# A change to a kernel

A Trainium2 kernel in raw Bass. Each change is traced through the code before it is run; then its result is given, and at the end why.

## The inputs

The reference program's inputs, by name, type and shape:

~~~text
x: float32 [8, 64, 256, 4]
x_txt: int32 [8, 77]
L0_tok_Wq_w: float32 [64, 64]
L0_tok_Wq_b: float32 [64]
L0_tok_Wk_w: float32 [64, 64]
L0_tok_Wk_b: float32 [64]
L0_tok_Wv_w: float32 [64, 64]
L0_tok_Wv_b: float32 [64]
L0_tok_w_bias: float32 [256, 256]
L0_tok_out_w: float32 [256, 256]
L0_tok_out_b: float32 [256]
L0_tok_ln_g: float32 [256]
L0_tok_ln_b: float32 [256]
L0_tok_local_mask: bool [256, 256]
L0_txt_emb_table: float32 [50257, 64]
L0_txt_conv_w: float32 [3, 64, 64]
L0_txt_conv_b: float32 [64]
L0_txt_spos0: float32 [64, 64]
L0_txt_spos1: float32 [64, 64]
L0_attn_q_proj_weight: float32 [256, 256]
L0_attn_k_proj_weight: float32 [256, 256]
L0_attn_v_proj_weight: float32 [256, 256]
L0_attn_o_proj_weight: float32 [256, 256]
L0_ffn_w_gate: int32 [768, 256]
L0_ffn_w_up: int32 [768, 256]
L0_ffn_w_down: int32 [256, 768]
~~~

## The kernel

This version passes the check below. Parts that the changes do not touch are left out, as marked.

~~~python
from contextlib import ExitStack
import numpy as np
import concourse.bass as bass
from concourse import mybir
B, F, L, H4, D = 8, 64, 256, 4, 64
MODEL = H4 * F
T = 77
S = L + T
HEADS, HD = 16, 16
HIDDEN = 768
P = 128
TILES = [(0, P), (P, P), (2 * P, T)]
KEND = [P, 2 * P, S]
QW = [S, S - P, T]
QOFF = [0, S, 2 * S - P]
PW = sum(QW)
CH = MODEL // P
HC = HIDDEN // P
SB = -(-S // 32)
EPS = 1e-5
STK_PARTS = 6
RUNS_Q = [(0, 3), (0, 2), (0, 1)]
RUNS_K = [(0, 3), (1, 2), (2, 1)]
STK = HD * STK_PARTS
MASKED = -1e30
LAST = B - 1
PAIRS = B // 2 - 1
PE_MAX_ORDER = ("r2 x0 r3 q0 o0 o1 r4 o2 r5 q1 r6 q2 r7 r8 q3 m0 d0 r9 d1 r10 d2 r11 v0 r12 v1 r13 v2 m1 f0").split()
ACT_MAX_ORDER = "x0 q0 q1 m0 q2 w0 q3 v0 v1 v2 m1 f0".split()
DVE_MAX_ORDER = "r2 r3 r4 o0 o1 r5 q0 o2 w0 r6 m0 q1 r7 r8 q2 r9 q3 r10 r11 d0 d1 r12 d2 r13 m1 f0".split()
POOL_MAX_ORDER = "w0 q0 q1 q2 q3".split()
PE_ORDER = "s0 s1 g0 u0 s2 w0 g1 u1 s3 g2 s4 u2 w1 g3 s5 u3 s6 g4 w2 u4 s7 g5 u5 r0 r1 w3".split()
ACT_ORDER = "s0 s1 t0 s2 h0 t1 s3 h1 t2 a0 s4 h2 t3 s5 a1 h3 s6 t4 a2 h4 s7 t5 h5".split()
DVE_ORDER = "a0 h0 n0 h1 h2 n1 h3 h4 n2 h5 r0 r1 n3".split()
POOL_ORDER = "s0 s1 a0 s2 h0 s3 h1 s4 h2 s5 h3 s6 p0 h4 s7 h5 p1".split()
HSCALE = 2.0 ** -4
ARENA = 13706
MIX_AVG, MIX_NORM = 5, 7
LN_STEPS = 8
HH = HEADS // 2
SM = [unit for h in (0, HH)
      for unit in [(0, h, HH, 4), (1, h, 4, 2), (1, h + 4, 4, 2)] + [(2, h + 2 * i, 2, 1) for i in range(4)]]
SMH = len(SM) // 2
def build(nc, x_mix, x_flat, tokens, pos, wkv, wq, bq, bk, bv, wbt, maskt, outw, rows3,
          emb, convw, spos, wqkv_t, wo_t, rmask, wgu, wd, out):
    f32, bf16, f16 = mybir.dt.float32, mybir.dt.bfloat16, mybir.dt.float16
    i32, u8 = mybir.dt.int32, mybir.dt.uint8
    ALU, ACT, AX = mybir.AluOpType, mybir.ActivationFunctionType, mybir.AxisListType
    ctx = ExitStack()
    with ctx:
        def sb(name, shape, dt=f32):
            return ctx.enter_context(nc.sbuf_tensor(name, shape, dt))
        def sem(name):
            return ctx.enter_context(nc.semaphore(name))
# ... lines 55 to 62 left out
        def carver():
            at = [0]
            def take(*dims, dt=f32, rows=P):
                words = int(np.prod(dims)) // (1 if dt == f32 else 2)
                part = arena[0:rows, at[0]:at[0] + words]
                at[0] += words
                assert at[0] <= ARENA
                part = part if dt == f32 else part.bitcast(dt)
                names = "abcd"[:len(dims)]
                return part.rearrange(f"p ({' '.join(names)}) -> p {' '.join(names)}", **dict(zip(names, dims)))
            return take
        early, late = carver(), carver()
# ... lines 75 to 83 left out
        selT = early(2, B // 2, T)
        wkv_sb = early(4 * F)
        wq_sb = early(P)
        bq_sb, bqh, bk_sb, ebk, ebk2, bv_sb, bvh = (early(1) for _ in range(7))
        wb_sb = early(2, L)
        wbm = early(2, L)
        ew = early(2, L)
        outw_sb = early(CH, MODEL)
        rows_sb = early(3, MODEL)
        xs = early(2, L)
        xf = early(2, MODEL)
        xfb = early(2, MODEL)
        ekv = early(2, 2, MODEL)
        tq = early(CH, L)
        sg = early(CH, L)
        rden = early(CH, L)
        yr = early(CH, L)
        yT = early(CH, L)
        hpre = early(2, MODEL)
# ... lines 103 to 125 left out
        QS, KS = ([x[:, :].rearrange("p (h t) -> p h t", h=HEADS) for x in xs2] for xs2 in (qstack, kstack))
        V = [sb(f"V{p}", [P, 3, HEADS, 32])[:, :, :, :] for p in range(2)]
# ... lines 128 to 135 left out
        OT = sb("OT", [P, 2, S])
# ... lines 137 to 157 left out
            .rearrange("p (c n) -> p c n", c=HC)
        bank = [ctx.enter_context(nc.psum_tensor(f"bank{i}", [P, 1024], f32)) for i in range(4)]
        half = [bank[0], bank[1]]
        PB = [bank[2][:, 0:512], bank[2][:, 512:1024]]
        TAIL = [(PB[0], PB[1]), (bank[0][:, 0:512], bank[0][:, 512:1024])]
        OB, MB = bank[3][:, 0:512], bank[3][:, 512:1024]
        TAIL_DOWN = [x[:, 0:MODEL] for x in (MB, OB, bank[1])]
        qk_dram = [nc.dram_tensor(f"qk_parts{p}", [2, CH, 3, P, S], bf16).ap() for p in range(2)]
        m_dram = [nc.dram_tensor(f"max_rows{p}", [2 * HH, S], bf16).ap() for p in range(2)]
        names = """loaded_tok loaded_text loaded_mixw loaded_outw loaded_wb loaded_rows loaded_attw loaded_ffw consts_ready gathered
        text_dve text_tr text_act text_mm ffw_cast mix_consts ew_ready
        x_loaded xf_loaded xfb_ready den_ready hn_ready kv_mm q_mm ek_ready tq_ready ekv_ready sg_ready nd_mm
        mixout_mm mix_avg mix_norm mix_rstd att_rstd ffn_rstd hg_ready resid_ready packed
        att_ln xt_tr xt_copied qk_mm part1 rest_ready part2 part3 v_mm v_copied stack_ones
        parts_stored stacked0 stacked1 row_max_mm row_max maxima_ready mt_tr mt_copied m_stored m_loaded0 m_loaded1
        st_mm exp_done selected pv_mm norm_steps normed oproj_mm attn_added
        ffn_ln att_applied ffn_applied fxt_tr fx_hi fx_lo gate_mm up_mm tanh_done a_ready h_ready h_hi h_lo down_mm final_ready
        out_stored held_pool held_dve held_sync held_act""".split()
        s = {n: sem(n) for n in names}
        block = ctx.enter_context(nc.Block())
        def since(n, k):
            return not isinstance(n, int) or n >= k
        def before(n, k):
            return not isinstance(n, int) or n < k
        def prep_banks(n):
            return PB if since(n, 1) else [PB[1], MB]
        @block.sync
        def _(sp):
            def load(dst, src, name):
                sp.dma_start(dst, src).then_inc(s[name], 16)
            def load_x(n):
                load(xs[:, :, :], x_mix[bass.ds(n, 1)].rearrange("a p h l -> (a p) h l"), "x_loaded")
            load_x(0)
            load(wkv_sb[:, :], wkv, "loaded_mixw")
            for dst, src in ((bk_sb, bk), (bq_sb, bq), (bv_sb, bv)):
                load(dst[:, :], src, "loaded_mixw")
            load(outw_sb[:, :, :], outw, "loaded_outw")
            load(rows_sb[:, :, :], rows3, "loaded_rows")
            weights = [[(wqkv_sb[:, :, :, :], wqkv_t, "loaded_attw"), (wo_sb[:, :, :], wo_t, "loaded_attw"),
                        (row_mask[:, :], rmask, "loaded_attw")],
                       [(stage_gu[:, 0], wgu[:, 0], "loaded_ffw")], [(stage_gu[:, 1], wgu[:, 1], "loaded_ffw")],
                       [(stage_d, wd, "loaded_ffw")]]
            def next_batch(n):
                sp.wait_ge(s["q_mm"], n)
                load_x(n)
            for n in range(1, 5):
                next_batch(n)
                for dst, src, name in weights[n - 1]:
                    load(dst, src, name)
            next_batch(5)
            next_batch(6)
            def store_parts(n, par):
                for part in range(3):
                    sp.wait_ge(s[f"part{part + 1}"], 4 * n + 4)
                    for qk, slot in enumerate((part, 2 - part)):
                        sp.dma_start(qk_dram[par][qk, :, slot].rearrange("c p t -> p c t"),
                                     parts[:, part, 2 * qk:2 * qk + 2, :]).then_inc(s["parts_stored"], 16)
            def load_stacks(n, par, reused=True):
                sp.wait_ge(s["parts_stored"], 96 * (n + 1))
                sp.sem_inc(s["held_sync"], 1)
                if reused:
                    sp.wait_ge(s["st_mm"], 16 * (n - 1))
                for qk, (dst, runs) in enumerate([(qstack[par], RUNS_Q), (kstack[par], RUNS_K)]):
                    rows = qk_dram[par][qk].rearrange("c r (i h) t -> (r i) c (h t)", i=HD)
                    r = 0
                    for first, count in runs:
                        sp.dma_start(dst[HD * r:HD * (r + count), :].rearrange("p (c w) -> p c w", c=CH),
                                     rows[HD * first:HD * (first + count)]).then_inc(s[f"stacked{par}"], 16)
                        r += count
            def max_rows(n, par, hf):
                sp.wait_ge(s["mt_copied"], 2 * n + hf + 1)
                sp.dma_start(m_dram[hf], mT[hf][:, :]).then_inc(s["m_stored"], 16)
                sp.wait_ge(s["m_stored"], 16 * (2 * n + hf + 1))
                sp.dma_start(QS[par][STK:STK + 2, HH * hf:HH * hf + HH, :],
                             m_dram[hf].rearrange("(r h) t -> r h t", r=2)).then_inc(s[f"m_loaded{hf}"], 16)
            def store_out(n):
                sp.wait_ge(s["final_ready"], 3 * n + 3)
                sp.sem_inc(s["held_sync"], 1)
                for dst, src in ((out[bass.ds(n, 1), 0:L, :].rearrange("a (t p) m -> p (a t) m", p=P),
                                  ost[:, 0:2, :]),
                                 (out[bass.ds(n, 1), L:S, :].rearrange("a p m -> (a p) m"), ost[0:T, 2, :])):
                    sp.dma_start(dst, src).then_inc(s["out_stored"], 16)
            def step(n, par):
                max_rows(n, par, 0)
                if before(n, LAST):
                    store_parts(n + 1, 1 - par)
                if since(n, 2):
                    store_out(n - 2)
                max_rows(n, par, 1)
                if before(n, LAST):
                    load_stacks(n + 1, 1 - par, since(n, 1))
            store_parts(0, 0)
            next_batch(LAST)
            load_stacks(0, 0, False)
            step(0, 0)
            step(1, 1)
            with sp.Fori(1, PAIRS) as i:
                step(2 * i, 0)
                step(2 * i + 1, 1)
            step(B - 2, 0)
            step(LAST, 1)
            store_out(B - 2)
            store_out(B - 1)
            sp.wait_ge(s["out_stored"], 32 * B)
            for hf in range(2):
                sp.wait_ge(s[f"m_loaded{hf}"], 16 * B)
        @block.gpsimd
        def _(pool):
            g = nc.gpsimd
            pool.dma_start(tok_sb[:, :], tokens).then_inc(s["loaded_tok"], 16)
            def load_xf(n):
                pool.dma_start(xf[:, :, :], x_flat[bass.ds(n, 1)].rearrange("a p t m -> (a p) t m")) \
                    .then_inc(s["xf_loaded"], 16)
            g.memset(ident[:, :], 0.0).then_inc(s["consts_ready"], 1)
            g.memset(identb[:, :], 0.0).then_inc(s["consts_ready"], 1)
            g.memset(causal[:, :], 0.0).then_inc(s["consts_ready"], 1)
            g.memset(nhalf[:, :], -0.5).then_inc(s["consts_ready"], 1)
            g.memset(one[:, :], 1.0).then_inc(s["consts_ready"], 1)
            pool.wait_ge(s["consts_ready"], 5)
            for m in (ident, identb):
                g.affine_select(out=m[:, :], in_=m[:, :], compare_op=ALU.not_equal, fill=1.0, base=0,
                                pattern=[[-1, P]], channel_multiplier=1).then_inc(s["consts_ready"], 1)
            g.affine_select(out=causal[:, :], in_=causal[:, :], compare_op=ALU.is_ge, fill=MASKED, base=0,
                            pattern=[[-1, P]], channel_multiplier=1).then_inc(s["consts_ready"], 1)
            pool.wait_ge(s["loaded_tok"], 16)
            for n in range(B):
                g.indirect_dma_start(emb_sb[:, n, :], None, emb,
                                     bass.IndirectOffsetOnAxis(tok_sb[:, n:n + 1], 0)) \
                    .then_inc(s["gathered"], 16)
            load_xf(0)
            for p in range(2):
# ... lines 289 to 293 left out
            for p in range(2):
                for b in range(2):
                    g.memset(V[p].rearrange("p t (c b j) w -> p t c b j w", b=2, j=4)[:, :, :, b, :, HD * (1 - b)],
                             1.0).then_inc(s["stack_ones"], 1)
            pool.wait_ge(s["loaded_rows"], 16)
            bias_row, gain_row, shift_row = (rows_sb[:, r:r + 1, :].to_broadcast([P, 2, MODEL]) for r in range(3))
            def residual_in(n):
                pool.wait_ge(s["xf_loaded"], 16 * (n + 1))
                if since(n, 1):
                    pool.wait_ge(s["mix_norm"], MIX_NORM * (n - 1) + 1)
                g.tensor_tensor(xfb[:, :, :], xf[:, :, :], bias_row, ALU.add).then_inc(s["xfb_ready"], 1)
                if before(n, LAST):
                    pool.wait_ge(s["xfb_ready"], n + 1)
                    pool.sem_inc(s["held_pool"], 1)
                    load_xf(n + 1)
            def inverse_root(n, counted, count, dst, src, done):
                pool.wait_ge(s[counted], count)
                g.tensor_tensor(dst[:, :], src[:, :], nhalf[:, 0:src.shape[1]], ALU.pow).then_inc(s[done], 1)
            def norm_scales(n, ln, nm, ve, rs, nb, rstd, steps=LN_STEPS):
                inverse_root(n, ln, steps * (n + 1), rs, ve, rstd)
                pool.wait_ge(s[rstd], 2 * n + 1)
                g.tensor_tensor(nb[:, :], nm[:, :], rs[:, :], ALU.mult).then_inc(s[rstd], 1)
            def mix_scales(n):
                norm_scales(n, "mix_norm", nm_m, ve_m, rs_m, nb_m, "mix_rstd", MIX_NORM)
            def gain(n):
                pool.wait_ge(s["hn_ready"], 2 * (n + 1))
                g.tensor_tensor(hg[:, :, :], hn[:, :, :], gain_row, ALU.mult).then_inc(s["hg_ready"], 1)
                pool.wait_ge(s["hg_ready"], n + 1)
                g.tensor_tensor(resid[:, bass.ds(n, 1), 0:2, :].rearrange("p a t m -> p (a t) m"), hg[:, :, :],
                                shift_row, ALU.add).then_inc(s["resid_ready"], 1)
            def att_inverse_root(n):
                norm_scales(n, "att_ln", nm_a, ve_a, rs_a, nb_a, "att_rstd")
            def third_part(n, c):
                pool.wait_ge(s["part2"], 4 * n + c + 1)
                g.tensor_tensor(parts[:, 2, c, :], rest[:, c, :], parts[:, 1, c, :], ALU.subtract) \
                    .then_inc(s["part3"], 1)
# ... lines 330 to 337 left out
            def pack(n, c):
                pool.wait_ge(s["normed"], 4 * n + 2 * c + 2)
                if since(n, 1) and c == 0:
                    pool.wait_ge(s["oproj_mm"], 3 * n)
                g.tensor_tensor(OT[:, c, :], oh[:, 2 * c, :], oh[:, 2 * c + 1, :], ALU.add) \
                    .then_inc(s["packed"], 1)
            def low_half(n, c):
                pool.wait_ge(s["h_hi"], HC * n + c + 1)
                g.tensor_tensor(hTl[:, c, :], hh[:, c % 2, :], hTh[:, c, :], ALU.subtract) \
                    .then_inc(s["h_lo"], 1)
            def ffn_inverse_root(n):
                norm_scales(n, "ffn_ln", nm_f, ve_f, rs_f, nb_f, "ffn_rstd")
            residual_in(0)
            residual_in(1)
            mix_scales(0)
            def mix_step(n):
                gain(n - 2)
                residual_in(n)
                mix_scales(n - 1)
            mix_step(2)
            att_inverse_root(0)
            mix_step(3)
            mix_step(4)
            for c in range(4):
                third_part(0, c)
            for n in range(5, B):
                mix_step(n)
            gain(LAST - 1)
            att_inverse_root(1)
            mix_scales(LAST)
            gain(LAST)
            def step(n):
                for item in POOL_MAX_ORDER:
                    kind, k = item[0], int(item[1])
                    if kind == "w" and since(n, 1):
                        ffn_inverse_root(n - 1)
                    elif kind == "q" and before(n, LAST):
                        if k == 0:
                            pool.wait_ge(s["parts_stored"], 96 * (n + 1))
                        third_part(n + 1, k)
                for item in POOL_ORDER:
                    kind, k = item[0], int(item[1])
                    if kind == "s":
                        keep_past(n, k)
                    elif kind == "p":
                        pack(n, k)
                    elif kind == "a" and before(n, LAST - 1):
                        att_inverse_root(n + 2)
                    elif kind == "h" and since(n, 1):
                        low_half(n - 1, k)
# ... lines 388 to 397 left out
        def _(act):
            a = nc.scalar
            act.dma_start(wq_sb[:, :], wq).then_inc(s["loaded_mixw"], 16)
            act.dma_start(wb_sb[:, :, :], wbt).then_inc(s["loaded_wb"], 16)
            act.dma_start(mask_sb[:, :, :], maskt).then_inc(s["loaded_wb"], 16)
            act.dma_start(pos_sb[:, :], pos).then_inc(s["loaded_text"], 16)
            act.dma_start(conv_sb[:, :, :], convw).then_inc(s["loaded_text"], 16)
            for b in range(2):
                act.dma_start(spos_sb[F * b:F * b + F, :, :], spos).then_inc(s["loaded_text"], 16)
            act.wait_ge(s["loaded_mixw"], 80)
            a.activation(ebk[:, :], bk_sb[:, :], ACT.Exp).then_inc(s["ew_ready"], 1)
            a.mul(bqh[:, :], bq_sb[:, :], 0.5).then_inc(s["ew_ready"], 1)
            act.wait_ge(s["mix_consts"], 1)
            a.activation(ew[:, :, :], wbm[:, :, :], ACT.Exp).then_inc(s["ew_ready"], 1)
            act.wait_ge(s["ew_ready"], 3)
            a.mul(ebk2[:, :], ebk[:, :], 2.0).then_inc(s["ew_ready"], 1)
            def key_exps(n):
                for t in range(2):
                    act.wait_ge(s["kv_mm"], 2 * n + t + 1)
                    if since(n, 1) and t == 0:
                        act.wait_ge(s["nd_mm"], 2 * n)
                    kv = half[0][:, 512 * t:512 * t + 512].rearrange("p (h w) -> p h w", h=2)
                    a.activation(ekv[:, t, 1, :].rearrange("p (h w) -> p h w", h=2), kv[:, :, 0:P], ACT.Exp) \
                        .then_inc(s["ek_ready"], 1)
            def query_gate(n):
                act.wait_ge(s["q_mm"], n + 1)
                if since(n, 1):
                    act.wait_ge(s["sg_ready"], n)
                a.activation(tq[:, :, :], PB[0].rearrange("p (c l) -> p c l", c=CH), ACT.Tanh, scale=0.5,
                             bias=bqh[:, 0:1]).then_inc(s["tq_ready"], 1)
                act.wait_ge(s["tq_ready"], n + 1)
                if since(n, 1):
                    act.wait_ge(s["mix_avg"], MIX_AVG * n)
                a.activation(sg[:, :, :], tq[:, :, :], ACT.Identity, bias=one[:, 0:1]).then_inc(s["sg_ready"], 1)
            def denominators(n):
                for c in range(CH):
                    act.wait_ge(s["nd_mm"], 2 * n + c + 1)
                    if since(n, 1) and c == 0:
                        act.wait_ge(s["mix_avg"], MIX_AVG * n)
                    a.activation(rden[:, c, :], half[1][:, 512 * c + L:512 * c + 2 * L], ACT.Copy,
                                 scale=ebk2[:, 0:1]).then_inc(s["den_ready"], 1)
            def mix_apply(n):
                act.wait_ge(s["mix_rstd"], 2 * (n + 1))
                if since(n, 1):
                    act.wait_ge(s["hg_ready"], n)
                for t in range(2):
                    a.activation(hn[:, t, :], hpre[:, t, :], ACT.Identity, bias=nb_m[:, t:t + 1],
                                 scale=rs_m[:, t:t + 1]).then_inc(s["hn_ready"], 1)
            def mix_step(n):
                denominators(n)
                key_exps(n + 1)
                if since(n, 2):
                    mix_apply(n - 2)
                query_gate(n + 1)
            act.wait_ge(s["consts_ready"], 8)
            def cast_ffn_weights(k):
                act.wait_ge(s["loaded_ffw"], 48)
                dst, src = ((wgu_sb[:, 0], stage_gu[:, 0]), (wgu_sb[:, 1], stage_gu[:, 1]), (wd_sb[:, :, :], stage_d))[k]
                a.copy(dst, src).then_inc(s["ffw_cast"], 1)
# ... lines 457 to 463 left out
            def xt_copy(n):
                act.wait_ge(s["xt_tr"], n + 1)
                if since(n, 1):
                    act.wait_ge(s["v_mm"], 3 * n)
                for c in range(CH):
                    a.copy(xlnT[:, c, :], prep_banks(n)[c][:, 0:S]).then_inc(s["xt_copied"], 1)
            def first_parts(n, c):
                act.wait_ge(s["qk_mm"], 4 * n + c + 1)
                if since(n, 1) and c == 0:
                    act.wait_ge(s["parts_stored"], 96 * n)
                a.copy(parts[:, 0, c, :], prep_banks(n)[c % 2][:, 0:S]).then_inc(s["part1"], 1)
            def second_parts(n, c):
                act.wait_ge(s["rest_ready"], 4 * n + c + 1)
                a.copy(parts[:, 1, c, :], rest[:, c, :]).then_inc(s["part2"], 1)
            def v_copy(n, par, t):
                r = TILES[t][1]
                act.wait_ge(s["v_mm"], 3 * n + t + 1)
                if since(n, 2) and t == 0:
                    act.wait_ge(s["pv_mm"], 4 * (n - 1))
                for b in range(2):
                    a.copy(V[par].rearrange("p t (c b j) w -> p t c b j w", b=2, j=4)
                           [0:r, t, :, b, :, HD * b:HD * b + HD],
                           prep_banks(n)[t % 2][0:r, 0:MODEL].rearrange("p (c b j w) -> p c b j w", c=2, b=2, j=4)[:, :, b]) \
                        .then_inc(s["v_copied"], 1)
            def chunk(n, c):
                first_parts(n, c)
                second_parts(n, c)
            def mt_copy(n, hf):
                act.wait_ge(s["mt_tr"], 2 * n + hf + 1)
                if since(n, 1):
                    act.wait_ge(s["m_stored"], 16 * (2 * n + hf - 1))
                a.copy(mT[hf][:, :], OB[0:2 * HH, :].bitcast(bf16)[:, 0:S]).then_inc(s["mt_copied"], 1)
            def norm_apply(n, tiles, rs, nb, rstd, applied, dst):
                act.wait_ge(s[rstd], 2 * n + 2)
                act.sem_inc(s["held_act"], 1)
                for t in tiles:
                    a.activation(dst[:, t, :], resid[:, bass.ds(n, 1), t, :].rearrange("p a m -> p (a m)"),
                                 ACT.Identity, bias=nb[:, t:t + 1], scale=rs[:, t:t + 1]).then_inc(s[applied], 1)
            def att_apply(n, tiles=range(3)):
                if since(n, 1):
                    act.wait_ge(s["xt_tr"], n)
                norm_apply(n, tiles, rs_a, nb_a, "att_rstd", "att_applied", xln)
            def ffn_apply(n):
                if since(n, 1):
                    act.wait_ge(s["fxt_tr"], n)
                norm_apply(n, range(3), rs_f, nb_f, "ffn_rstd", "ffn_applied", xlnf)
# ... lines 510 to 518 left out
            def fx_high(n):
                act.wait_ge(s["fxt_tr"], n + 1)
                if since(n, 1):
                    act.wait_ge(s["up_mm"], HC * n)
                a.copy(xfh[:, :, :], bank[2][:, :].rearrange("p (c w) -> p c w", c=2)[:, :, 0:S]) \
                    .then_inc(s["fx_hi"], 1)
            def gate_tanh(n, c, src=PB[0]):
                act.wait_ge(s["gate_mm"], HC * n + c + 1)
                if since(n, 1) or c >= 2:
                    act.wait_ge(s["a_ready"], HC * n + c - 1)
                a.activation(tg[:, c % 2, :], src[:, 0:S], ACT.Tanh, scale=0.5 / 127.0).then_inc(s["tanh_done"], 1)
            def h_high(n, c):
                act.wait_ge(s["h_ready"], HC * n + c + 1)
                if since(n, 1) and c == 0:
                    act.wait_ge(s["down_mm"], 3 * n)
                a.copy(hTh[:, c, :], hh[:, c % 2, :]).then_inc(s["h_hi"], 1)
            def step(n, par):
                for item in ACT_MAX_ORDER:
                    kind, k = item[0], int(item[1])
                    if kind == "m":
                        mt_copy(n, k)
                    elif kind in "xqv" and before(n, LAST):
                        if kind == "x":
                            xt_copy(n + 1)
                        elif kind == "q":
                            chunk(n + 1, k)
                        else:
                            v_copy(n + 1, 1 - par, k)
                    elif kind in "wf" and since(n, 1):
                        (ffn_apply if kind == "w" else fx_high)(n - 1)
                for item in ACT_ORDER:
                    kind, k = item[0], int(item[1])
                    if kind == "s":
                        exps(n, k)
                    elif kind == "a" and before(n, LAST - 1):
                        att_apply(n + 2, (k,))
                    elif kind in "th" and since(n, 1):
                        (gate_tanh if kind == "t" else h_high)(n - 1, k)
# ... lines 557 to 571 left out
            act.wait_ge(s["stack_ones"], 8)
            denominators(6)
            v_copy(0, 0, 0)
            key_exps(7)
            v_copy(0, 0, 1)
            mix_apply(4)
            v_copy(0, 0, 2)
            query_gate(7)
            cast_ffn_weights(0)
            denominators(7)
            mix_apply(5)
            cast_ffn_weights(1)
            cast_ffn_weights(2)
            mix_apply(6)
            att_apply(1)
            mix_apply(7)
            act.wait_ge(s["ffw_cast"], 3)
            step(0, 0)
            step(1, 1)
            with act.Fori(1, PAIRS) as i:
                step(2 * i, 0)
                step(2 * i + 1, 1)
            step(B - 2, 0)
            step(LAST, 1)
# ... lines 596 to 603 left out
        def _(dve):
# ... lines 605 to 607 left out
            v.memset(xcT[F:F + 1, :, :], 1.0).then_inc(s["text_dve"], 1)
            dve.wait_ge(s["loaded_wb"], 32)
            v.tensor_tensor(wbm[:, :, :], wb_sb[:, :, :], mask_sb[:, :, :], ALU.mult).then_inc(s["mix_consts"], 1)
            xe = resid[0:T, :, 2, 0:F]
            x1 = resid[0:T, :, 2, 2 * F:3 * F]
            def text_embed():
                dve.wait_ge(s["loaded_text"], 64)
                dve.wait_ge(s["gathered"], 16 * B)
                dve.wait_ge(s["text_dve"], 3)
                v.scalar_tensor_tensor(out=xe, in0=emb_sb[:, :, :], scalar=float(F) ** 0.5,
                                       in1=pos_sb[:, :].unsqueeze(1).to_broadcast([T, B, F]),
                                       op0=ALU.mult, op1=ALU.add).then_inc(s["text_dve"], 1)
            def text_columns():
                dve.wait_ge(s["text_tr"], 1)
                for k, b in enumerate((PB[1], MB)):
                    v.tensor_copy(xcT[0:F, 4 * k:4 * k + 4, 2:T + 2],
                                  b[0:F, 0:4 * T].rearrange("p (b t) -> p b t", b=4)) \
                        .then_inc(s["text_dve"], 1)
            def text_softmax_in():
                dve.wait_ge(s["text_mm"], 1)
                v.tensor_copy(x1, PB[1][0:T, :].rearrange("p (n f) -> p n f", n=B)).then_inc(s["text_dve"], 1)
                dve.wait_ge(s["text_dve"], 7)
                v.tensor_reduce(smx[:, 0, :], xe, axis=AX.X, op=ALU.max).then_inc(s["text_dve"], 1)
# ... lines 631 to 645 left out
            def text_selectors():
                for k, b in enumerate((PB[1], MB)):
                    dve.wait_ge(s["text_tr"], 2 + k)
                    v.tensor_copy(selT[:, k, :, :], b[:, 0:4 * T].rearrange("p (b t) -> p b t", b=4)) \
                        .then_inc(s["text_dve"], 1)
            def text_positions():
                for odd, bank_ in enumerate((PB[1], MB)):
                    dve.wait_ge(s["text_mm"], 2 + odd)
                    v.tensor_copy(resid[0:T, :, 2, :].rearrange("p (m o) (k w f) -> p o k m w f", o=2, k=2, w=2)
                                  [:, odd, :, :, 1, :],
                                  bank_[0:T, :].rearrange("p (k m f) -> p k m f", k=2, m=B // 2)) \
                        .then_inc(s["text_dve"], 1)
            def mix_kv(n, t):
                dve.wait_ge(s["ek_ready"], 2 * n + t + 1)
                kv = half[0][:, 512 * t:512 * t + 512].rearrange("p (h w) -> p h w", h=2)
                v.tensor_tensor(ekv[:, t, 0, :].rearrange("p (h w) -> p h w", h=2),
                                ekv[:, t, 1, :].rearrange("p (h w) -> p h w", h=2), kv[:, :, P:2 * P],
                                ALU.mult).then_inc(s["ekv_ready"], 1)
            def mix_divide(n, c):
                dve.wait_ge(s["den_ready"], 2 * n + c + 1)
                v.reciprocal(rden[:, c, :], rden[:, c, :]).then_inc(s["mix_avg"], 1)
            def mix_average(n, c):
                dve.wait_ge(s["mix_avg"], MIX_AVG * n + 2 * c + 1)
                v.scalar_tensor_tensor(out=yr[:, c, :], in0=rden[:, c, :], scalar=ebk[:, 0:1],
                                       in1=half[1][:, 512 * c:512 * c + L],
                                       op0=ALU.mult, op1=ALU.mult).then_inc(s["mix_avg"], 1)
            def mix_gate(n):
                dve.wait_ge(s["mix_avg"], MIX_AVG * n + 4)
                dve.wait_ge(s["sg_ready"], n + 1)
                if since(n, 1):
                    dve.wait_ge(s["mixout_mm"], n)
                v.scalar_tensor_tensor(out=yT[:, :, :], in0=yr[:, :, :], scalar=bvh[:, 0:1], in1=sg[:, :, :],
                                       op0=ALU.add, op1=ALU.mult).then_inc(s["mix_avg"], 1)
            def mix_norm(n):
                dve.wait_ge(s["mixout_mm"], n + 1)
                dve.wait_ge(s["xfb_ready"], n + 1)
                if since(n, 1):
                    dve.wait_ge(s["hn_ready"], 2 * n)
                v.tensor_tensor(hpre[:, :, :], OB.rearrange("p (t m) -> p t m", t=2), xfb[:, :, :], ALU.add) \
                    .then_inc(s["mix_norm"], 1)
                dve.wait_ge(s["mix_norm"], MIX_NORM * n + 1)
                for t in range(2):
                    v.bn_stats(st_m[:, t, :], hpre[:, t, :]).then_inc(s["mix_norm"], 1)
                dve.wait_ge(s["mix_norm"], MIX_NORM * n + 3)
                dve.sem_inc(s["held_dve"], 1)
                for t in range(2):
                    v.bn_aggr(mv_m[:, t, :], st_m[:, t, :]).then_inc(s["mix_norm"], 1)
                dve.wait_ge(s["mix_norm"], MIX_NORM * n + 5)
                v.tensor_scalar(nm_m[:, :], mv_m[:, :, 0], -1.0, None, ALU.mult).then_inc(s["mix_norm"], 1)
                v.tensor_scalar(ve_m[:, :], mv_m[:, :, 1], EPS, None, ALU.add).then_inc(s["mix_norm"], 1)
            dve.wait_ge(s["loaded_mixw"], 80)
            v.tensor_scalar(bvh[:, :], bv_sb[:, :], 0.5, None, ALU.mult).then_inc(s["mix_consts"], 1)
            v.memset(mx[:, :, :], 0.0).then_inc(s["mix_consts"], 1)
            v.memset(MB[:, S:32 * SB], 1.0).then_inc(s["mix_consts"], 1)
            dve.wait_ge(s["mix_consts"], 4)
            dve.wait_ge(s["ew_ready"], 4)
            def mix_step(n, text_first=None, text_last=None):
                for c in range(CH):
                    mix_divide(n, c)
                    if before(n, LAST):
                        mix_kv(n + 1, c)
                    mix_average(n, c)
                mix_gate(n)
                if text_first:
                    text_first()
                if since(n, 1):
                    mix_norm(n - 1)
                if text_last:
                    text_last()
# ... lines 715 to 721 left out
            def norm_stats(n, name, stats, mv, nm, ve):
# ... lines 723 to 732 left out
                v.tensor_scalar(ve[:, :], mv[:, :, 1], EPS, None, ALU.add).then_inc(s[name], 1)
            def att_stats(n):
                dve.wait_ge(s["resid_ready"], n + 1)
                dve.sem_inc(s["held_dve"], 1)
                if since(n, 1):
                    dve.wait_ge(s["att_applied"], 3 * n)
                dve.sem_inc(s["held_dve"], 1)
                norm_stats(n, "att_ln", st_a, mv_a, nm_a, ve_a)
            def take_rest(n, c):
                dve.wait_ge(s["part1"], 4 * n + c + 1)
                if since(n, 1):
                    dve.wait_ge(s["part3"], 4 * n + c - 3)
                v.tensor_tensor(rest[:, c, :], prep_banks(n)[c % 2][:, 0:S], parts[:, 0, c, :], ALU.subtract) \
                    .then_inc(s["rest_ready"], 1)
            def row_max(n, u):
                t, h0, nh, per = SM[u]
                rows = TILES[t][1]
                dve.wait_ge(s["row_max_mm"], len(SM) * n + u + 1)
                src = half[u % 2][0:rows, :].rearrange("p (h w) -> p h w", h=nh)[:, :, 0:KEND[t]]
                v.tensor_reduce(mx[0:rows, t, h0:h0 + nh], src, axis=AX.X, op=ALU.max).then_inc(s["row_max"], 1)
# ... lines 753 to 761 left out
            def add_attention(n, t):
                rows = TILES[t][1]
                dve.wait_ge(s["oproj_mm"], 3 * n + (2 if t < 2 else 3))
                src = (MB[:, 0:MODEL], MB[:, MODEL:2 * MODEL], OB[:, 0:MODEL])[t]
                r = resid[0:rows, bass.ds(n, 1), t, :].rearrange("p a m -> p (a m)")
                v.tensor_tensor(r, r, src[0:rows, :], ALU.add).then_inc(s["attn_added"], 1)
# ... lines 768 to 782 left out
            def ffn_stats(n):
                dve.wait_ge(s["attn_added"], 3 * n + 3)
                dve.sem_inc(s["held_dve"], 1)
                if since(n, 1):
                    dve.wait_ge(s["ffn_applied"], 3 * n)
                dve.sem_inc(s["held_dve"], 1)
                norm_stats(n, "ffn_ln", st_f, mv_f, nm_f, ve_f)
            def fx_low(n):
                dve.wait_ge(s["fx_hi"], n + 1)
                if since(n, 1):
                    dve.wait_ge(s["up_mm"], HC * n)
                v.tensor_tensor(xfl[:, :, :], bank[2][:, :].rearrange("p (c w) -> p c w", c=2)[:, :, 0:S],
                                xfh[:, :, :], ALU.subtract).then_inc(s["fx_lo"], 1)
# ... lines 796 to 814 left out
            def step(n):
                for item in DVE_MAX_ORDER:
                    kind, k = item[0], int(item[1:])
                    if kind == "r":
                        row_max(n, k)
                    elif kind == "m":
                        split_max(n, k)
                    elif kind == "q" and before(n, LAST):
                        take_rest(n + 1, k)
                    elif kind == "o" and since(n, 1):
                        add_attention(n - 1, k)
                    elif kind == "w" and since(n, 1):
                        ffn_stats(n - 1)
                    elif kind == "f" and since(n, 1):
                        fx_low(n - 1)
                    elif kind == "d" and since(n, 2):
                        finish(n - 2, k)
                for item in DVE_ORDER:
                    kind, k = item[0], int(item[1])
                    if kind == "n":
                        normalise(n, k)
                    elif kind == "r" and before(n, LAST):
                        row_max(n + 1, k)
                    elif kind == "a" and before(n, LAST - 1):
                        att_stats(n + 2)
                    elif kind == "h" and since(n, 1):
                        hidden(n - 1, k)
            def text_out():
                text_positions()
                dve.wait_ge(s["text_dve"], 18)
                att_stats(0)
            mix_step(3, None, text_out)
            def rests(c0):
                take_rest(0, c0)
                take_rest(0, c0 + 1)
            mix_step(4, lambda: rests(0))
            mix_step(5, lambda: rests(2))
            mix_step(6)
            mix_step(LAST)
            row_max(0, 0)
            row_max(0, 1)
            att_stats(1)
            mix_norm(LAST)
            dve.wait_ge(s["loaded_attw"], 48)
            step(0)
            step(1)
            with dve.Fori(2, B - 2) as n:
                step(n)
            step(B - 2)
            step(LAST)
            for t in range(3):
# ... lines 866 to 875 left out
        def _(pe):
            mm, tr = nc.tensor.matmul, nc.tensor.transpose
            def text_transpose():
                pe.wait_ge(s["consts_ready"], 8)
                pe.wait_ge(s["text_dve"], 4)
                for n in range(B):
                    last = tr((PB[1], MB)[n // 4][0:F, T * (n % 4):T * (n % 4) + T], resid[0:T, n, 2, 0:F], ident[0:T, 0:T])
                last.then_inc(s["text_tr"], 1)
            def text_convolve():
                pe.wait_ge(s["loaded_text"], 64)
                pe.wait_ge(s["text_dve"], 6)
                for n in range(B):
                    for tap in range(3):
                        last = mm(PB[1][0:T, n * F:(n + 1) * F], xcT[:, n, tap:tap + T], conv_sb[:, tap, :],
                                  start=(tap == 0), stop=(tap == 2))
                last.then_inc(s["text_mm"], 1)
            def text_transpose_selectors():
                pe.wait_ge(s["text_dve"], 14)
                for k, b in enumerate((PB[1], MB)):
                    for m in range(B // 2):
                        last = tr(b[:, T * m:T * m + T], selx[:, k, 2 * m:2 * m + 2, :].rearrange("p n f -> p (n f)"),
                                  ident[0:T, 0:T])
                    last.then_inc(s["text_tr"], 1)
            def text_soft_positions():
                pe.wait_ge(s["text_dve"], 16)
                for odd, bank_ in enumerate((PB[1], MB)):
                    r0 = F * odd
                    for k in range(2):
                        for m in range(B // 2):
                            o = F * (B // 2 * k + m)
                            last = mm(bank_[0:T, o:o + F], selT[r0:r0 + F, k, m, :], spos_sb[r0:r0 + F, k, :],
                                      start=True, stop=True)
                    last.then_inc(s["text_mm"], 1)
            def key_value(n):
                pe.wait_ge(s["x_loaded"], 16 * (n + 1))
                for t in range(2):
                    if since(n, 1):
                        pe.wait_ge(s["ekv_ready"], 2 * n)
                    for h in range(2):
                        last = mm(half[0][:, 512 * t + 256 * h:512 * t + 256 * h + 256],
                                  xs[:, h, P * t:P * t + P], wkv_sb[:, :], start=True, stop=True)
                    last.then_inc(s["kv_mm"], 1)
            def queries(n):
                if since(n, 1):
                    pe.wait_ge(s["tq_ready"], n)
                for h in range(2):
                    last = mm(PB[0][:, L * h:L * h + L], wq_sb[:, :], xs[:, h, :], start=True, stop=True)
                last.then_inc(s["q_mm"], 1)
            def averages(n):
                pe.wait_ge(s["ekv_ready"], 2 * n + 2)
                for c in range(CH):
                    if since(n, 1):
                        pe.wait_ge(s["mix_avg"], MIX_AVG * (n - 1) + 2 * c + 2)
                    for nd in range(2):
                        for t in range(2):
                            last = mm(half[1][:, 512 * c + L * nd:512 * c + L * nd + L],
                                      ekv[:, t, nd, P * c:P * c + P], ew[:, t, :], start=(t == 0), stop=(t == 1))
                    last.then_inc(s["nd_mm"], 1)
            def mix_project(n):
                pe.wait_ge(s["mix_avg"], MIX_AVG * (n + 1))
                if since(n, 1):
                    pe.wait_ge(s["mix_norm"], MIX_NORM * (n - 1) + 1)
                for t in range(2):
                    for c in range(CH):
                        last = mm(OB[:, MODEL * t:MODEL * t + MODEL], yT[:, c, P * t:P * t + P], outw_sb[:, c, :],
                                  start=(c == 0), stop=(c == CH - 1))
                last.then_inc(s["mixout_mm"], 1)
            def mix_step(n):
                averages(n)
                key_value(n + 1)
                if since(n, 1):
                    mix_project(n - 1)
                queries(n + 1)
            pe.wait_ge(s["loaded_mixw"], 80)
            key_value(0)
            queries(0)
            pe.wait_ge(s["ew_ready"], 4)
            mix_step(0)
            pe.wait_ge(s["loaded_outw"], 16)
            text_transpose()
            mix_step(1)
            text_convolve()
            mix_step(2)
            text_transpose_selectors()
            def transpose_tokens(src, name, banks=PB):
                for t, (t0, rows) in enumerate(TILES):
                    for c in range(CH):
                        last = tr(banks[c][:, t0:t0 + rows], src[0:rows, t, P * c:P * c + P], ident[0:rows, 0:rows])
                last.then_inc(s[name], 1)
            def att_transpose(n):
# ... lines 966 to 970 left out
                if not since(n, 2):
                    pe.wait_ge(s["text_dve"], 18)
                    pe.wait_ge(s["tq_ready"], B if n == 1 else 1)
                transpose_tokens(xln, "xt_tr", prep_banks(n))
            def query_key(n, c):
# ... lines 976 to 1057 left out
            def ffn_transpose(n):
                pe.wait_ge(s["ffn_applied"], 3 * (n + 1))
                if not before(n, LAST):
                    pe.wait_ge(s["h_ready"], HC * n)
                else:
                    pe.wait_ge(s["v_copied"], 6 * B if isinstance(n, int) and n == B - 2 else 6 * (n + 3))
                transpose_tokens(xlnf, "fxt_tr")
            def ffn_product(n, c, gu, dst):
                for kc in range(CH):
                    for x in (xfh, xfl):
                        last = mm(dst[:, 0:S], wgu_sb[:, gu, kc, P * c:P * c + P], x[:, kc, :],
                                  start=(kc == 0 and x is xfh), stop=(kc == CH - 1 and x is xfl))
                last.then_inc(s[("gate_mm", "up_mm")[gu]], 1)
            def gate(n, c):
                if c == 0:
                    pe.wait_ge(s["fx_lo"], n + 1)
                else:
                    pe.wait_ge(s["a_ready"], HC * n + c)
                ffn_product(n, c, 0, PB[0])
            def up(n, c):
                if c:
                    pe.wait_ge(s["h_ready"], HC * n + c)
                ffn_product(n, c, 1, PB[1])
            def down_products(dst, t, c):
                t0, rows = TILES[t]
                for x in (hTh, hTl):
                    last = mm(dst[0:rows, :], x[:, c, t0:t0 + rows], wd_sb[:, c, :],
                              start=(c == 0 and x is hTh), stop=(c == HC - 1 and x is hTl))
                return last
# ... lines 1087 to 1097 left out
            def stacks_loaded(par, turns):
                pe.wait_ge(s[f"stacked{par}"], 16 * (len(RUNS_Q) + len(RUNS_K)) * turns)
            def step(n, par, next_turns):
                for item in PE_MAX_ORDER:
                    kind, k = item[0], int(item[1:])
                    if kind == "r":
                        scores_for_max(n, par, k)
                    elif kind == "m":
                        transpose_max(n, k)
                    elif kind in "xqv" and before(n, LAST):
                        if kind == "x":
                            att_transpose(n + 1)
                        elif kind == "q":
                            query_key(n + 1, k)
                        else:
                            values(n + 1, k)
                    elif kind == "o" and since(n, 1):
                        out_project(n - 1, k)
                    elif kind == "f" and since(n, 1):
                        ffn_transpose(n - 1)
                    elif kind == "d" and since(n, 2):
                        down(n - 2, k)
                for item in PE_ORDER:
                    kind, k = item[0], int(item[1])
                    if kind == "s":
                        if k in (0, 4):
                            pe.wait_ge(s[f"m_loaded{k // 4}"], 16 * (n + 1))
                        scores_transposed(n, par, k)
                    elif kind == "w":
                        weighted_values(n, par, k)
                    elif kind == "r" and before(n, LAST):
                        if k == 0:
                            stacks_loaded(1 - par, next_turns)
                        scores_for_max(n + 1, 1 - par, k)
                    elif kind in "gu" and since(n, 1):
                        (gate if kind == "g" else up)(n - 1, k)
# ... lines 1134 to 1199 left out
def kernel(**inputs):
# ... lines 1201 to 1205 left out
    def halves(w):
        return w.T.reshape(-1, P, w.shape[0]).transpose(1, 0, 2)
    def two_heads(*ws):
        top = [m for w in ws for m in (w.T, z)]
        low = [m for w in ws for m in (z, w.T)]
        return np.concatenate([np.concatenate(top, 1), np.concatenate(low, 1)], 0)
    def by_column(w):
        return w.reshape(CH, HH, HD, MODEL).transpose(0, 2, 1, 3).reshape(MODEL, MODEL)
    def column(b):
        return np.concatenate([b, b]).reshape(P, 1)
# ... lines 1216 to 1225 left out
        x_mix=xm.transpose(0, 3, 1, 2).reshape(B, 2, 2, F, L).transpose(0, 2, 3, 1, 4).reshape(B, P, 2, L),
        x_flat=xm.transpose(0, 2, 3, 1).reshape(B, 2, P, MODEL).transpose(0, 2, 1, 3),
        tokens=x["x_txt"].T, pos=pos,
        wkv=two_heads(x["L0_tok_Wk_w"], x["L0_tok_Wv_w"]), wq=two_heads(x["L0_tok_Wq_w"]),
# ... lines 1230 to 1244 left out
    for name, a in arrays.items():
# ... lines 1246 to 1248 left out
        args.append(nc.dram_tensor(f"in_{name}", a.shape, dt, kind="ExternalInput").ap())
    args.append(nc.dram_tensor("out", (B, S, MODEL), mb.dt.float32, kind="ExternalOutput").ap())
# ... lines 1251 to 1254 left out
~~~

## The check

Each version is built for the chip and then run in the instruction-level simulator with its race detector on. The run must end, and the outputs must be finite and agree with the reference within bounds. A version can fail by a data race, a semaphore race, a deadlock, NaN or inf, wrong values, a read of memory that it has not written, or a refusal by the build. The simulator fills memory that was never written with NaN and refuses most reads of bytes that still belong to an earlier tile.

## Change 1, to the kernel above

~~~diff
--- before.py
+++ after.py
@@ -34,7 +34,7 @@
 DVE_ORDER = "a0 h0 n0 h1 h2 n1 h3 h4 n2 h5 r0 r1 n3".split()
 POOL_ORDER = "s0 s1 a0 s2 h0 s3 h1 s4 h2 s5 h3 s6 p0 h4 s7 h5 p1".split()
 HSCALE = 2.0 ** -4
-ARENA = 13706
+ARENA = 14218
 MIX_AVG, MIX_NORM = 5, 7
 LN_STEPS = 8
 HH = HEADS // 2
@@ -90,7 +90,7 @@
         ew = early(2, L)
         outw_sb = early(CH, MODEL)
         rows_sb = early(3, MODEL)
-        xs = early(2, L)
+        xs = early(2, 2, L)
         xf = early(2, MODEL)
         xfb = early(2, MODEL)
         ekv = early(2, 2, MODEL)
@@ -186,7 +186,7 @@
             def load(dst, src, name):
                 sp.dma_start(dst, src).then_inc(s[name], 16)
             def load_x(n):
-                load(xs[:, :, :], x_mix[bass.ds(n, 1)].rearrange("a p h l -> (a p) h l"), "x_loaded")
+                load(xs[:, n % 2, :, :], x_mix[bass.ds(n, 1)].rearrange("a p h l -> (a p) h l"), "x_loaded")
             load_x(0)
             load(wkv_sb[:, :], wkv, "loaded_mixw")
             for dst, src in ((bk_sb, bk), (bq_sb, bq), (bv_sb, bv)):
@@ -198,14 +198,15 @@
                        [(stage_gu[:, 0], wgu[:, 0], "loaded_ffw")], [(stage_gu[:, 1], wgu[:, 1], "loaded_ffw")],
                        [(stage_d, wd, "loaded_ffw")]]
             def next_batch(n):
-                sp.wait_ge(s["q_mm"], n)
+                if n > 1:
+                    sp.wait_ge(s["q_mm"], n - 1)
                 load_x(n)
             for n in range(1, 5):
                 next_batch(n)
                 for dst, src, name in weights[n - 1]:
                     load(dst, src, name)
-            next_batch(5)
-            next_batch(6)
+            for n in range(5, B):
+                next_batch(n)
             def store_parts(n, par):
                 for part in range(3):
                     sp.wait_ge(s[f"part{part + 1}"], 4 * n + 4)
@@ -247,7 +248,6 @@
                 if before(n, LAST):
                     load_stacks(n + 1, 1 - par, since(n, 1))
             store_parts(0, 0)
-            next_batch(LAST)
             load_stacks(0, 0, False)
             step(0, 0)
             step(1, 1)
@@ -913,13 +913,13 @@
                         pe.wait_ge(s["ekv_ready"], 2 * n)
                     for h in range(2):
                         last = mm(half[0][:, 512 * t + 256 * h:512 * t + 256 * h + 256],
-                                  xs[:, h, P * t:P * t + P], wkv_sb[:, :], start=True, stop=True)
+                                  xs[:, n % 2, h, P * t:P * t + P], wkv_sb[:, :], start=True, stop=True)
                     last.then_inc(s["kv_mm"], 1)
             def queries(n):
                 if since(n, 1):
                     pe.wait_ge(s["tq_ready"], n)
                 for h in range(2):
-                    last = mm(PB[0][:, L * h:L * h + L], wq_sb[:, :], xs[:, h, :], start=True, stop=True)
+                    last = mm(PB[0][:, L * h:L * h + L], wq_sb[:, :], xs[:, n % 2, h, :], start=True, stop=True)
                 last.then_inc(s["q_mm"], 1)
             def averages(n):
                 pe.wait_ge(s["ekv_ready"], 2 * n + 2)
~~~

### Trace

1. The diff, hunk by hunk.
   - `ARENA` goes from 13706 to 14218 words.
   - `xs` becomes `early(2, 2, L)`: 1024 fp32 words instead of 512, so every later `early` buffer moves up 512 words.
   - `load_x(n)` writes `xs[:, n % 2, :, :]` and still increments `x_loaded` by 16.
   - `next_batch(n)` waits for `q_mm` >= n-1 instead of n, and only if n > 1.
   - The unrolled loads become `for n in range(5, B)`, which takes in batch 7.
   - `next_batch(LAST)` after `store_parts(0, 0)` is removed.
   - `key_value` and `queries` read `xs[:, n % 2, ...]`.

2. Arena. The growth is 14218 - 13706 = 512 words, which equals the growth of `xs`. If `early` ended exactly at the old limit, `assert at[0] <= ARENA` still holds. The growth is 2048 bytes per partition. The total SBUF use cannot be formed, since many allocations are left out.

3. Overlay. Do the `late` buffers, carved from the same arena, now meet other `early` buffers? The carves in lines 137 to 157 are left out, so it is not visible which `late` buffer covers the shifted words. The question remains open and carries no weight of its own.

4. Shapes. `early(2, 2, L)` rearranges to `p a b c` with a = 2, b = 2, c = 256.
   - `xs[:, n % 2, :, :]` is [128, 2, 256]. The source, `x_mix[bass.ds(n, 1)]` as `(a p) h l`, is also [128, 2, 256].
   - `xs[:, n % 2, h, P * t:P * t + P]` is [128, 128], and `xs[:, n % 2, h, :]` is [128, 256], as before.
   - Every call to `load_x`, `key_value` and `queries` that is shown uses a Python integer, so `n % 2` is static. Operand legality closes.

5. Reuse of a slot. Could load n overwrite batch n-2 while PE still reads it? On PE, `key_value(n-2)` precedes `queries(n-2)` in both the opening code and `mix_step`. The last matmul of `queries(n-2)` raises `q_mm` to n-1. The Trainium skill's TensorE page states that matmuls start and complete in program order.
   - n = 2: the wait is `q_mm` >= 1, so queries(0) is done and slot 0 is free.
   - n = 4: the wait is `q_mm` >= 3, so queries(2) is done and slot 0 is free.
   - n = 7: the wait is `q_mm` >= 6, so queries(5) is done and slot 1 is free.

   The write-after-read side is closed by `sp.wait_ge(s["q_mm"], n - 1)`.

6. Progress. Does moving batch 7 ahead of `store_parts(0, 0)` form a cycle? It waits for `q_mm` >= 6, which queries(5) provides. The old `next_batch(6)` stood at the same place in SP's stream with the same wait value. The move therefore adds no larger wait there, and no new deadlock appears.

7. Read after write, first trips. Which increments can satisfy PE's `pe.wait_ge(s["x_loaded"], 16 * (n + 1))`?
   - SP issues `load_x(0)`, the other initial loads, then `next_batch(1)`. For n = 1 the guard `if n > 1` skips the wait, so `load_x(1)` is issued with nothing showing that load 0 has landed.
   - Both DMAs increment `x_loaded`, up to 32 in all.
   - `key_value(0)` waits for 16. Counted on `x_loaded` alone, that value could be made of, say, 12 increments from load 0 and 4 from load 1.

   In the old code `next_batch(1)` waited for `q_mm` >= 1. That implied queries(0), `key_value(0)` before it, and its wait on `x_loaded` 16, so at most one load was ever outstanding on this semaphore.

8. Does issue order on the SP queue close this? Both loads are HWDGE copies of 128 partitions, which spread over 16 SDMA engines that finish independently. The Trainium skill's page "DMA: Bandwidth & Descriptors" says that two in-flight DMAs sharing a semaphore can meet the first one's threshold before all its data has landed, and it asks for one semaphore per in-flight slot. It also says that completion is not FIFO per issuing engine. The loads between load 0 and load 1 increment `loaded_mixw`, `loaded_outw` and `loaded_rows`, and SP waits on none of them. PE does wait for `loaded_mixw` at 80 before `key_value(0)`. No wait printed on SP separates the two loads.

9. Middle and last trips.
   - n = 2: `load_x(2)` waits for `q_mm` >= 1, which proves only that load 0 was waited for. Load 1 may still be in flight. `key_value(1)` waits for 32, and increments of load 2 can help reach it.
   - n = 4: `q_mm` >= 3 proves batches 0 to 2. Load 3 may be in flight beside load 4 while `key_value(3)` waits for 64.
   - n = 7: `q_mm` >= 6 proves batches 0 to 5. Loads 6 and 7 may overlap, and `key_value(6)` waits for 112.

   The ambiguity recurs for the later consecutive pairs. Only the last wait, 128 in `key_value(7)`, equals the total of all loads, and it is unambiguous.

10. Comparison with the other streams that use intermediate thresholds. `load_xf(n + 1)` is issued only after `xfb_ready` n+1, which itself follows `xf_loaded` 16(n+1), so that semaphore has one outstanding transfer. The stacks alternate between `stacked0` and `stacked1`. `loaded_mixw` is waited for only at its total: five DMAs, 80. `x_loaded` has neither protection after the change.

11. Consequence in data. If the wait passes early, PE reads parts of `xs[:, 0]` not yet written, which would be stale or unwritten bytes. That depends on the schedule. The ambiguous wait itself needs no unlucky timing for a race detector to object.

12. Weighing. Slot reuse, shapes and progress close; the overlay and the SBUF total stay unresolved on unseen lines. The fault met first is `key_value(0)` waiting for `x_loaded` 16 while loads 0 and 1 may both be incrementing it. A semaphore race is the forecast; a data race on `xs` from the same cause, or on a shifted overlay, ranks second.

Verdict before the run: it fails with a semaphore race (chance of passing: 7 in 100).

### Result

The version failed with a semaphore race.

~~~text
SemaphoreRace: SP (I-64) increments semaphore 117:x_loaded from 32 to 48 and is not ordered after PE (I-3781)'s wait for it >= 32, which can be met by SP (I-59) (incremented it to 32) and also by this update: on hardware the wait may pass after either.
~~~

## Trying a fix

Step 9 found this at n = 2: `load_x(2)` (SP I-64, 32 to 48) waits only for `q_mm` >= 1, so it is unordered with `key_value(1)`'s wait for 32 and load 1 (I-59). Each slot needs its own semaphore, which keeps both loads in flight.

~~~diff
--- before.py
+++ after.py
@@ -167,5 +167,5 @@
         names = """loaded_tok loaded_text loaded_mixw loaded_outw loaded_wb loaded_rows loaded_attw loaded_ffw consts_ready gathered
         text_dve text_tr text_act text_mm ffw_cast mix_consts ew_ready
-        x_loaded xf_loaded xfb_ready den_ready hn_ready kv_mm q_mm ek_ready tq_ready ekv_ready sg_ready nd_mm
+        x_loaded0 x_loaded1 xf_loaded xfb_ready den_ready hn_ready kv_mm q_mm ek_ready tq_ready ekv_ready sg_ready nd_mm
         mixout_mm mix_avg mix_norm mix_rstd att_rstd ffn_rstd hg_ready resid_ready packed
         att_ln xt_tr xt_copied qk_mm part1 rest_ready part2 part3 v_mm v_copied stack_ones
@@ -187,5 +187,5 @@
                 sp.dma_start(dst, src).then_inc(s[name], 16)
             def load_x(n):
-                load(xs[:, n % 2, :, :], x_mix[bass.ds(n, 1)].rearrange("a p h l -> (a p) h l"), "x_loaded")
+                load(xs[:, n % 2, :, :], x_mix[bass.ds(n, 1)].rearrange("a p h l -> (a p) h l"), f"x_loaded{n % 2}")
             load_x(0)
             load(wkv_sb[:, :], wkv, "loaded_mixw")
@@ -908,5 +908,5 @@
                     last.then_inc(s["text_mm"], 1)
             def key_value(n):
-                pe.wait_ge(s["x_loaded"], 16 * (n + 1))
+                pe.wait_ge(s[f"x_loaded{n % 2}"], 16 * (n // 2 + 1))
                 for t in range(2):
                     if since(n, 1):
~~~

Load n now shares a semaphore only with loads of its parity. Its wait for `q_mm` >= n-1 follows `queries(n-2)`, hence `key_value(n-2)`'s wait for 16 * (n // 2), so no count is ambiguous. The printed list grows from 88 to 89 semaphores. The remaining risks are left-out uses of `x_loaded`, the shifted arena overlay, and weight loads now issued one batch earlier. They rest on unseen lines and weigh less than the closed ordering. Chance of passing: 82 in 100.

The patched version passed the check.

The pass confirms the per-slot counts; the patched version was not run on a chip. The patch cures the fault: the loads wait as they did in change 1, but each semaphore has at most one load outstanding. It gives up no overlap and no part of the change, at the price of one more semaphore. The first pair, which the message did not name, is separated by the same lines. The pass also bears out the overlay and the earlier weight loads under this check, though no run tested them alone.

## Why change 1 failed

The rule is that an increment which a wait did not count, but by which it can also be met, must be ordered after that wait or after the increments it counted. The message applies it, and the Trainium skill's DMA page agrees, with stale data seen on trn2. In the passing kernel `sp.wait_ge(s["q_mm"], n)` put `key_value(n-1)` and its wait before load n. Change 1 lets load n go out before that wait is known to be met, so a chip could read a partly loaded `xs` slot; this was not run on a chip.

The trace in hindsight. The forecast was right. Step 9 holds the reported pair: "increments of load 2 can help reach it". Step 12 is false here: "The fault met first is `key_value(0)` waiting for `x_loaded` 16". The message reports the wait for 32. SP has no wait between loads 0 and 1 in the code, but why the checker did not name that pair is not printed. The arena and overlay doubts of steps 2 and 3 rested on left-out lines. The patched version keeps the doubled `xs` and `ARENA = 14218` and passes, so neither was in itself a fault under this check.

To carry over. When the wait before a DMA is loosened, check whether two DMAs can now be in flight on one counting semaphore while a reader waits for an intermediate value. If so, order the uncounted increment after that wait or after the increments it counted, or give each slot its own semaphore, as here.
